# A change to a kernel

A Trainium2 kernel in Tile. Each change is traced through the code before it is run; then its result is given, and at the end why.

## The inputs

The reference program's inputs, by name, type and shape:

~~~text
L0_attn_hidden_states: float32 [2, 1024, 512]
L0_attn_Wq: float32 [512, 1024]
L0_attn_Wk: float32 [512, 1024]
L0_attn_Wv: float32 [512, 2048]
L0_attn_Wg: float32 [512, 2048]
L0_attn_Ws: float32 [512, 1024]
L0_attn_Wo: float32 [2048, 512]
L0_attn_g_norm_weight: float32 [128]
L0_ffn_w_router: float32 [2, 512]
L0_ffn_w_fc: float32 [2, 2048, 512]
L0_ffn_w_proj: float32 [2, 512, 2048]
~~~

## The kernel

This version passes the check below. Parts that the changes do not touch are left out, as marked.

~~~python
from contextlib import ExitStack, nullcontext
import concourse.bass as bass
import concourse.tile as tile
from concourse.ap import dram_disjoint_views
from concourse import mybir
from concourse.bass import ts
from concourse.masks import make_identity
from concourse._compat import with_exitstack
F32 = mybir.dt.float32
AF = mybir.ActivationFunctionType
ALU = mybir.AluOpType
AX = mybir.AxisListType
P = 128
B, T, D = 2, 1024, 512
NT = B * T // P
NBLK = B * T // 512
DC = D // P
NE, HID = 2, 2048
HQ = 512
NHQ = HID // HQ
H, DK, DV, M = 16, 64, 128, 64
HG = 4
NG = H // HG
NPR = HG // 2
NC = T // P
EPS = 1e-5
NSLOT = 17 * P
REGION = NSLOT + P
ROW = D + 4
NOTOK = 1 << 20
def x1_block(blk):
    return (blk + NBLK // 2) % NBLK
NTB = T // P
FIRST = ((2, 4, 2, 4, 1, 4), (4, 4, 4, 2, 2))
LAST = ((4, 4, 4, 2, 2, 1), (4, 4, 4, 2, 1, 1))
NPASS = 6
# ... lines 37 to 51 left out
):
    nc = tc.nc
    PSUM = bass.MemoryType.PSUM
    const = ctx.enter_context(tc.tile_pool(name="const", bufs=1))
    large = ctx.enter_context(tc.tile_pool(name="large", bufs=11))
    sums = ctx.enter_context(tc.tile_pool(name="sums", bufs=6))
    wpool = ctx.enter_context(tc.tile_pool(name="wq", bufs=1))
    work = ctx.enter_context(tc.tile_pool(name="work", bufs=2))
    small = ctx.enter_context(tc.tile_pool(name="small", bufs=3))
    ps2 = ctx.enter_context(tc.tile_pool(name="ps2", bufs=2, space=PSUM))
    ps1 = ctx.enter_context(tc.tile_pool(name="ps1", bufs=1, space=PSUM))
    def token_rows(ph):
        return [large_tile([P, 4, ROW], f"x{ph}_{blk}") for blk in range(NBLK)]
    def large_tile(shape, name):
        return large.tile(shape, F32, tag="big", name=name)
    def sum_tile(shape, name):
        return sums.tile(shape, F32, tag="sum", name=name)
    rows = token_rows(0)
    wrow = wpool.tile([P, P, DC, NE], F32, tag="wq", name="wrow")
# ... lines 71 to 79 left out
    ident = const.tile([P, P], F32, tag="ident", name="ident")
    make_identity(nc, ident)
    ones = const.tile([P, P], F32, tag="ones", name="ones")
    nc.gpsimd.memset(ones, 1.0)
    causal = const.tile([P, NPR, P], F32, tag="causal", name="causal")
# ... lines 85 to 94 left out
    eps = const.tile([P, 1], F32, tag="eps", name="eps")
    nc.gpsimd.memset(eps, EPS)
    warm = const.tile([P, 1], F32, tag="warm", name="warm")
    nc.scalar.activation(warm, eps, AF.Sqrt)
    strict = const.tile([P, P], F32, tag="strict", name="strict")
    nc.gpsimd.tensor_tensor(strict, causal[:, 0, :], ident, ALU.subtract)
    wd = const.tile([P, DC, P], F32, tag="wd", name="wd")
# ... lines 102 to 106 left out
    toki = const.tile([P, NT], mybir.dt.int32, tag="toki", name="toki")
    nc.gpsimd.iota(toki, pattern=[[P, NT]], base=0, channel_multiplier=1)
    tokid = const.tile([P, NT], F32, tag="tokid", name="tokid")
    nc.gpsimd.tensor_copy(tokid, toki)
    tili = const.tile([P, NT], mybir.dt.int32, tag="tili", name="tili")
    nc.gpsimd.iota(tili, pattern=[[P, NT]], base=0, channel_multiplier=0)
    tile0 = const.tile([P, NT], F32, tag="tile0", name="tile0")
    nc.gpsimd.tensor_copy(tile0, tili)
    def number_tokens(rows, blk, to):
        nc.gpsimd.tensor_copy(
            rows[blk][:, :, ROW - 1 : ROW].bitcast(mybir.dt.int32),
            toki[:, ts(to, 4)].unsqueeze(2),
        )
    for blk in range(NBLK):
        number_tokens(rows, blk, x1_block(blk))
    gn = const.tile([P, 1], F32, tag="gn", name="gn")
    nc.sync.dma_start(out=gn, in_=g_norm)
    gnh = const.tile([P, 1], F32, tag="gnh", name="gnh")
    nc.vector.tensor_scalar(gnh, gn, 0.5, None, ALU.mult)
    sk_st = const.tile([P, NPR, 2 * M], F32, tag="sk", name="sk")
    sv_st = const.tile([P, NPR, DV], F32, tag="sv", name="sv")
    nc.gpsimd.memset(sk_st, 0.0)
    sloti = work.tile([P, 2 * P], mybir.dt.int32, tag="e", name="sloti")
    nc.gpsimd.iota(sloti, pattern=[[1, 2 * P]], base=0, channel_multiplier=0)
    slot = work.tile([P, 2 * P], F32, tag="uT", name="slot")
# ... lines 132 to 137 left out
    vg_sums = [tc.dram_tile([P, 2 * 4 * 512], F32, name=f"vgs{g}") for g in range(NG)]
    ks_sums = [tc.dram_tile([P, 2 * 4 * 256], F32, name=f"kss{g}") for g in range(NG)]
    def load_w(src, name):
        t = large_tile([P, src.shape[1]], name)
        nc.sync.dma_start(out=t, in_=src)
        return t
    def layernorm_T(src, rows, xT, b, ph):
        for blk in range(2 * b, 2 * b + 2):
            xT[blk] = large_tile([P, DC, 512], f"xnT{ph}_{blk}")
            for j in range(4):
                nm = f"{ph}_{blk}_{j}"
                xn = work.tile([P, D], F32, tag="xr", name=f"xr{nm}")
# ... lines 150 to 154 left out
                st = small.tile([P, 6], F32, tag="bnst", name=f"bnst{nm}")
                nc.vector.bn_stats(st, x)
                mv = small.tile([P, 2], F32, tag="mv", name=f"mv{nm}")
                nc.vector.bn_aggr(mv, st)
                rstd = small.tile([P, 1], F32, tag="rstd", name=f"rstd{nm}")
# ... lines 160 to 163 left out
                tp = ps1.tile([P, DC, P], F32, tag="tr", name=f"ln{nm}")
# ... lines 165 to 168 left out
    A_TAGS = ("kET", "v", "sg", "msk")
    OP_TAGS = ((ps2, "at"), (ps2, "at"), (ps1, "ok"), (ps1, "ov"))
    def small_t(shape, tag, name, dt=F32, bufs=2):
        return small.tile(shape, dt, tag=tag, name=name, bufs=bufs)
    def load_expert(src, e, ck, name):
        t = large_tile([P, src.shape[2]], name)
        nc.sync.dma_start(
            out=t, in_=src[bass.ds(e * NHQ + ck, 1), :, :].rearrange("o p f -> p (o f)")
        )
        return t
    class Mixture:
        def __init__(self, ph, plan, split):
            self.ph, self.rows, self.split = ph, None, split
            self.passes, self.groups = plan
            self.starts = [sum(self.passes[:j]) for j in range(NPASS)]
            self.e1 = small_t([P, NT], "e1", f"e1{ph}")
            self.run = small_t([P, NT], "run", f"run{ph}")
            self.before = small_t([P, NT], "bef", f"bef{ph}")
            self.pos = small_t([P, NT], "pos", f"pos{ph}", mybir.dt.int32)
            self.own = small_t([P, NPASS], "own", f"own{ph}")
            self.seen = self.ranked = self.done = 0
            self.deferred = not split
        def feed(self):
# ... lines 192 to 194 left out
            st = small.tile([P, 6], F32, tag="bnst", name=f"bnst{nm}")
            V.bn_stats(st, row[:, 0:D])
            V.bn_aggr(row[:, D : D + 2], st)
            prod = work.tile([P, D], F32, tag="xr" if self.split else "sq", name=f"pr{nm}")
# ... lines 199 to 205 left out
        def settle(self):
            while self.done < len(self.groups) and self.seen >= self.ranked + self.groups[self.done]:
                self.rank(self.groups[self.done])
                self.done += 1
        def rank(self, n):
# ... lines 211 to 221 left out
            rp = ps1.tile([P, NT], F32, tag="st", name=f"rp{nm}")
# ... lines 223 to 241 left out
        def count(self, name, *ns):
            total = ps1.tile([P, len(ns)], F32, tag="tr", name=f"{name}p{self.ph}")
            for i, n in enumerate(ns):
                nc.tensor.matmul(
                    total[:, i : i + 1], lhsT=ones, rhs=self.run[:, n - 1 : n],
                    start=True, stop=True,
                )
            return total
# ... lines 250 to 270 left out
        def load_outer(self):
            self.wp0 = load_expert(w_proj, self.ex[0], 0, f"wp{self.ph}_0_0")
        def pick(self):
# ... lines 274 to 276 left out
            one = work.tile([P, n, s], F32, tag="qT", name="one")
# ... lines 278 to 280 left out
            for half in range(2):
                pp = ps2.tile([P, 2, s], F32, tag="at", name=f"pick{half}")
# ... lines 283 to 290 left out
        def normalize(self):
            self.xn = []
            for i in range(self.ranked):
                row = self.rows[0][:, i, :]
                xn = work.tile([P, D], F32, tag=("og", "th")[i // 2], name=f"xn0_{i}")
                nc.vector.tensor_scalar(
                    xn, row[:, 0:D], row[:, D : D + 1], row[:, D + 1 : D + 2],
                    ALU.subtract, ALU.mult,
                )
                self.xn.append(xn)
        def load_tokens(self, ps):
            n = self.passes[ps]
            raw = large_tile([P, n, ROW], f"xs{self.ph}_{ps}")
            nc.sync.dma_start(
                out=raw,
                in_=xs[bass.ds(self.first[ps], n * P), :].rearrange("(j p) f -> p j f", p=P),
            )
            return raw
# ... lines 309 to 372 left out
    def ffn(m, views):
        ph, PASSES = m.ph, m.passes
        first, ex, weight, ready, made = m.first, m.ex, {}, {}, {}
        def weigh_tokens(ps, raw):
            n = PASSES[ps]
            mw = small_t([P, n], "mw", f"mw{ph}_{ps}")
            d = small_t([P, n], "d", f"d{ph}_{ps}")
            nc.vector.tensor_tensor(
                d.unsqueeze(2), raw[:, :, D + 1 : D + 2], raw[:, :, D + 2 : D + 3], ALU.mult
            )
            nc.vector.scalar_tensor_tensor(mw, d, -1.0, d, ALU.mult, ALU.min)
            nc.scalar.activation(mw, mw, AF.Exp)
            nc.vector.tensor_scalar(mw, mw, 2.0, 2.0, ALU.mult, ALU.add)
            nc.vector.reciprocal(mw, mw)
            weight[ps] = mw
        def prepare(ps, raw):
            n = PASSES[ps]
            xT = ready[ps] = large_tile([P, DC, n * P], f"xsT{ph}_{ps}")
            for j in range(n):
                xn = work.tile([P, D], F32, tag="og", name=f"xn{ph}_{ps}_{j}")
# ... lines 393 to 396 left out
                tp = ps1.tile([P, DC, P], F32, tag="tr", name=f"lt{ph}_{ps}_{j}")
# ... lines 398 to 403 left out
        def activate(h, hc, nm, psum=False):
            n = h.shape[-1]
            t = work.tile([P, n], F32, tag="sq", name=f"t{nm}")
            if psum:
                r = work.tile([P, n], F32, tag="th", name=f"r{nm}")
                nc.scalar.activation(r, h, AF.Relu, scale=0.5)
                m.mark_dve = nc.vector.scalar_tensor_tensor(t, h, 0.5, r, ALU.mult, ALU.add)
            else:
                m.mark_dve = nc.vector.scalar_tensor_tensor(t, h, 0.5, h, ALU.mult, ALU.max)
            at = work.tile([P, n], F32, tag=A_TAGS[hc], name=f"a{nm}", bufs=3)
            nc.scalar.activation(at, t, AF.Square)
            return at
        def hidden(ps, ck, xT, wfc, a):
            n = PASSES[ps] * P
            for hc in range(HQ // P):
                nm = f"{ph}_{ps}_{ck}_{hc}"
                hp = ps2.tile([P, n], F32, tag="pj", name=f"hp{nm}")
# ... lines 421 to 429 left out
        def token_sums(ps, xT):
            lo, hi = slice(0, 256), slice(256, 512)
            T = sum_tile([P, 3, 2, 256], f"T{ph}_{ps}")
            b12 = xT[:, 0:2, hi]
            V = nc.vector
            V.tensor_tensor(T[:, 0], b12, xT[:, 0:2, lo], ALU.subtract)
            yield
            V.tensor_tensor(T[:, 1], xT[:, 2:4, hi], T[:, 0], ALU.subtract)
            yield
            V.tensor_tensor(b12, xT[:, 2:4, hi], b12, ALU.subtract)
            yield
            V.tensor_tensor(T[:, 2], xT[:, 2:4, lo], T[:, 1], ALU.subtract)
            ready[ps, "T"] = T[:, 0], T[:, 1], b12, T[:, 2]
        def weight_sums(ps, ck, wfc):
            w = wfc.rearrange("p (k d h) -> p k d h", k=2, d=2)
            lo, hi = slice(0, 256), slice(256, 512)
            S = sum_tile([P, 3, 2, 256], f"S{ph}_{ps}_{ck}")
            a21 = w[:, 0, :, hi]
            G = nc.gpsimd
# ... lines 449 to 455 left out
        def output_sums(ps, ck, wp):
            w = wp.rearrange("p (k q d) -> p k q d", k=2, q=2)
            lo, hi = slice(0, 256), slice(256, 512)
            R = sum_tile([P, 3, 2, 256], f"R{ph}_{ps}_{ck}")
            b12 = w[:, 0, :, hi]
            G = nc.gpsimd
# ... lines 462 to 468 left out
        def unit_sums(ps, ck, q, a):
            nm = f"Q{ph}_{ps}_{ck}_{q}"
            if ck % 2 == 0:
                S = work.tile([P, 4, 256], F32, tag="qT", name=nm)
                S = [S[:, i, :] for i in range(4)]
            else:
                S = []
                for tag in A_TAGS[2 * q : 2 * q + 2]:
                    t = work.tile([P, 2, 256], F32, tag=tag, name=nm + tag, bufs=3)
                    S += [t[:, 0, :], t[:, 1, :]]
            lo, hi = slice(0, 256), slice(256, 512)
            V = nc.vector
# ... lines 481 to 485 left out
        def flush():
            while late:
                late.pop(0)()
        def hidden_fast(ps, ck, xT, T, wfc, S, a, sums):
# ... lines 490 to 492 left out
            for q in range(2):
                nm = f"{ph}_{ps}_{ck}_{q}"
                first, second = ts(q, P), slice(256 + q * P, 256 + (q + 1) * P)
                U = ps2.tile([P, 256], F32, tag="pj", name=f"hU{nm}")
                V = ps2.tile([P, 256], F32, tag="pj", name=f"hV{nm}")
                C = ps1.tile([P, 256], F32, tag="st", name=f"hC{nm}")
                def product(bank, left, right, start):
                    for d in range(2):
                        m.mark = nc.tensor.matmul(
                            bank, lhsT=left[:, d, :], rhs=right[:, d, :],
                            start=start and d == 0, stop=d == 1, skip_group_check=True,
                        )
                def keep(name):
                    t = work.tile([P, 256], F32, tag=name, name=f"{name}{nm}")
                    nc.scalar.copy(t, U)
                    return t
                hA = work.tile([P, 512], F32, tag="oT", name=f"hA{nm}")
                hB = work.tile([P, 512], F32, tag="oT", name=f"hB{nm}")
                product(U, w[:, 0, :, first], xT[:, 0:2, lo], True)
                p1 = keep("rC")
                product(V, S[0][:, :, first], T[0], True)
                product(C, w[:, 1, :, first], xT[:, 2:4, lo], True)
                added = nc.vector.tensor_tensor(hA[:, lo], C, p1, ALU.add)
                with tc.issue_after(added.ins):
                    flush()
                yield
                product(U, S[1][:, :, first], T[1], False)
                u2 = keep("e")
                yield
                product(U, S[2][:, :, first], T[2], False)
# ... lines 523 to 546 left out
        def project_fast(ps, ck, a, S, wp, R, p, raw):
# ... lines 548 to 550 left out
            if ck == 0:
                for i, (pool, tag) in enumerate(OP_TAGS[1:]):
                    p[i] = pool.tile([P, 2, 256], F32, tag=tag, name=f"o{i}_{nm}")
                p["sum"] = large_tile([P, 4, 2, 256], f"osum_{nm}")
            acc = p["sum"]
            def product(bank, left, right, first, last):
                for t in range(2):
                    for q in range(2):
                        nc.tensor.matmul(
                            bank[:, t, :], lhsT=left(q)[:, ts(t, P)], rhs=right(q),
                            start=first and q == 0 and (t == 0 or last),
                            stop=last and q == 1, skip_group_check=True,
                        )
                        yield
            def keep(i, left, right):
                yield from product(p[i], left, right, ck == 0, ck == NHQ - 1)
            def add(i, left, right):
                bank = ps2.tile([P, 2, 256], F32, tag="at", name=f"oa{i}_{nm}")
                yield from product(bank, left, right, True, True)
                if ck == 0:
                    nc.scalar.copy(acc[:, i], bank)
                else:
                    nc.vector.tensor_tensor(acc[:, i], bank, acc[:, i], ALU.add)
# ... lines 574 to 580 left out
        def finish_fast(ps, p, raw):
            V, acc = nc.vector, p["sum"]
            u3 = work.tile([P, 2, 256], F32, tag="th", name=f"ou3{ph}_{ps}")
# ... lines 584 to 601 left out
        def project(ps, ck, a, wp, ops, raw):
            for j in range(PASSES[ps]):
                if ck == 0:
                    pool, tag = OP_TAGS[j]
                    ops.append(pool.tile([P, D], F32, tag=tag, name=f"op{ph}_{ps}_{j}"))
                for hc in range(HQ // P):
                    nc.tensor.matmul(
                        ops[j], lhsT=a[hc][:, ts(j, P)], rhs=wp[:, ts(hc, D)],
                        start=(ck == 0 and hc == 0), stop=(ck == NHQ - 1 and hc == HQ // P - 1),
                    )
                    yield
                if ck == NHQ - 1:
                    y = raw[:, j, 0:D]
                    nc.vector.scalar_tensor_tensor(
                        y, ops[j], weight[ps][:, j : j + 1], y, ALU.mult, ALU.add
                    )
                    send(ps, j, raw)
        def run(steps, n):
            for _ in range(n if steps else 0):
                next(steps, None)
        pending = ending = None
        late = []
        for ps in range(NPASS):
            fast = PASSES[ps] == 4
            ops = {} if fast else []
            for ck in range(NHQ):
# ... lines 628 to 643 left out
                if fast:
                    S, R = weight_sums(ps, ck, wfc), output_sums(ps, ck, wp)
# ... lines 646 to 652 left out
                    S, R = made.pop("S"), made.pop("R")
# ... lines 654 to 697 left out
        for _ in pending:
# ... lines 699 to 704 left out
    class Attention:
        def __init__(self, ph):
            self.ph, self.rows, self.xT = ph, [None] * NBLK, [None] * NBLK
            self.vg, self.ks, self.q, self.o = {}, {}, {}, {}
            self.pe = None
        def norm(self, b):
            return layernorm_T(x1, self.rows, self.xT, b, self.ph)
        def load_rows(self, blk):
            self.rows[blk] = large_tile([P, 4, ROW], f"x{self.ph}_{blk}")
            for j in range(4):
                nc.sync.dma_start(
                    out=self.rows[blk][:, j, 0:D], in_=x1[ts(x1_block(blk) * 4 + j, P), :]
                )
            number_tokens(self.rows, blk, blk)
        def weight_sums(self):
            G = nc.gpsimd
            def sums(b11, b12, b21, b22, T):
                G.tensor_tensor(T[:, 0], b12, b11, ALU.subtract)
                yield
                G.tensor_tensor(T[:, 1], b22, T[:, 0], ALU.subtract)
                yield
                G.tensor_tensor(b12, b22, b12, ALU.subtract)
                yield
                G.tensor_tensor(T[:, 2], b21, T[:, 1], ALU.subtract)
                yield
            def store(to, T, t3):
                nc.sync.dma_start(out=to[:, 0:2], in_=T[:, 0:2])
                nc.sync.dma_start(out=to[:, 2], in_=t3)
                nc.sync.dma_start(out=to[:, 3], in_=T[:, 2])
            def load(j):
                g, d = j // 3, j % 3
                if d == 2:
                    return load_w(w_ks[g], f"kw{g}")
                w = large_tile([P, 4, 512], f"gw{g}_{d}")
                for i, src in enumerate((w_v, w_g)):
                    nc.sync.dma_start(
                        out=w[:, 2 * i : 2 * i + 2, :],
                        in_=src[g].rearrange("p (k d n) -> p k d n", k=2, d=2)[:, :, d, :],
                    )
                return w
            w = None
            for j in range(3 * NG):
                g, d = j // 3, j % 3
                if w is None:
                    w = load(j)
                if d < 2:
                    parts = w[:, 0], w[:, 2], w[:, 1], w[:, 3]
                    to = vg_sums[g].rearrange("p (t d n) -> p t d n", t=4, d=2)[:, :, d, :]
                    T = sum_tile([P, 3, 512], f"G{g}_{d}")
                else:
                    w = w.rearrange("p (k d n c) -> p k d n c", k=2, d=2, n=2)
                    parts = w[:, 0, :, 0], w[:, 0, :, 1], w[:, 1, :, 0], w[:, 1, :, 1]
                    to = ks_sums[g].rearrange("p (t d c) -> p t d c", t=4, d=2)
                    T = sum_tile([P, 3, 2, 256], f"K{g}")
                for i, _ in enumerate(sums(*parts, T)):
                    if i == 3:
                        store(to, T, parts[1])
                    if i == 1:
                        ahead = load(j + 1) if j != 2 and j + 1 < 3 * NG else None
                    yield
                w = ahead
        def load_values_gates(self, b, g):
            nm = f"{b}_{g}"
            sums = vg_sums[g].rearrange("p (h t d n) -> p h t d n", h=2, t=2, d=2)
            T = []
            wv = load_w(w_v[g], f"wv{nm}").rearrange("p (k d n) -> p k d n", k=2, d=2)
            for h in range(2):
                T.append(large_tile([P, 2, 2, 512], f"vgT{h}_{nm}"))
                nc.sync.dma_start(out=T[h], in_=sums[:, h])
                if h == 0:
                    b22 = sum_tile([P, 2, 512], f"wg{nm}")
                    nc.sync.dma_start(
                        out=b22, in_=w_g[g].rearrange("p (k d n) -> p k d n", k=2, d=2)[:, 1]
                    )
            self.vg[b, g] = wv[:, 0], wv[:, 1], b22, T[0][:, 0], T[0][:, 1], T[1][:, 0], T[1][:, 1]
        def load_keys_slots(self, b, g):
            nm = f"{b}_{g}"
            w = w_ks[g].rearrange("p (k d n c) -> p k d n c", k=2, d=2, n=2)
            B = sum_tile([P, 3, 2, 256], f"wks{nm}")
            for k in range(2):
                nc.sync.dma_start(out=B[:, k], in_=w[:, k, :, 0])
            T = large_tile([P, 4, 2, 256], f"ksT{nm}")
            nc.sync.dma_start(out=T, in_=ks_sums[g].rearrange("p (t d c) -> p t d c", t=4, d=2))
            nc.sync.dma_start(out=B[:, 2], in_=w[:, 1, :, 1])
            self.ks[b, g] = B[:, 0], B[:, 1], B[:, 2], T[:, 0], T[:, 1], T[:, 2], T[:, 3]
        def load_queries(self, b, g):
            self.q[b, g] = wpool.tile([P, DC * HG * DK], F32, tag="wq", name=f"wq{b}_{g}")
            nc.sync.dma_start(out=self.q[b, g], in_=w_q[g])
        def load_outputs(self, b, g):
            self.o[b, g] = load_w(w_o[g], f"wo{b}_{g}")
    def attention(att, then, then_steps, weight_steps):
        rows, xT = att.rows, att.xT
        then.rows = rows
        def on_pe(op, *args, **kw):
            with tc.issue_after(att.pe.ins) if att.pe else nullcontext():
                att.pe = op(*args, **kw)
        def product(bank, left, right, start):
            for d in range(2):
                on_pe(
                    nc.tensor.matmul,
                    bank, lhsT=left[:, d], rhs=right[:, d],
                    start=start and d == 0, stop=d == 1, skip_group_check=True,
                )
        def halves(u):
            x = xT[u.blk]
            t0, t1 = (ts(v.c % 4, P) for v in (u, units[u.n + 1]))
            return x[:, 0:2, t0], x[:, 2:4, t0], x[:, 0:2, t1], x[:, 2:4, t1]
        def token_sums(u):
            a11, a12, a21, a22 = halves(u)
            u.S = S = sum_tile([P, 4, 2, P], f"X{u.nm}")
            V = nc.vector
            V.tensor_tensor(S[:, 0], a21, a22, ALU.add)
            V.tensor_tensor(S[:, 1], S[:, 0], a11, ALU.subtract)
            V.tensor_tensor(S[:, 2], a11, a21, ALU.subtract)
            V.tensor_tensor(S[:, 3], a12, S[:, 1], ALU.subtract)
        def values_gates(u):
            pair = u, units[u.n + 1]
            B11, B21, B22, T1, T2, T3, T4 = att.vg[u.b, u.g]
            a11, a12, a21, a22 = halves(u)
            U = ps1.tile([P, 512], F32, tag="ok", name=f"U{u.nm}")
            def keep(bank, tag, name):
                t = work.tile([P, 512], F32, tag=tag, name=f"{name}{u.nm}")
                nc.scalar.copy(t, bank)
                return t
            def out(tag, v):
                return work.tile([P, 512], F32, tag=tag, name=f"{tag}{v.nm}", bufs=3)
            def gate(v, bank, other):
                v.sg = out("sg", v)
                nc.vector.tensor_tensor(v.sg, bank, other, ALU.add)
                th = work.tile([P, HG * DV], F32, tag="th", name=f"th{v.nm}")
                nc.scalar.activation(th, v.sg, AF.Tanh, scale=0.5)
                nc.vector.scalar_tensor_tensor(v.sg, th, 1.0, v.sg, ALU.add, ALU.mult)
            product(U, a11, B11, True)
            p1 = keep(U, "th", "p1")
            token_sums(u)
            yield
            C = ps2.tile([P, 512], F32, tag="pj", name=f"C{u.nm}")
            product(C, a12, B21, True)
            u.v = out("v", u)
            nc.vector.tensor_tensor(u.v, C, p1, ALU.add)
            yield
            V = ps2.tile([P, 512], F32, tag="pj", name=f"V{u.nm}")
            product(V, u.S[:, 0], T1, True)
            p5 = keep(V, "th", "p5")
            product(U, u.S[:, 1], T2, False)
            u2 = keep(U, "xr", "u2")
            yield
            product(V, u.S[:, 3], B22, False)
            gate(u, V, u2)
            yield
            product(U, u.S[:, 2], T3, False)
            gate(pair[1], U, p5)
            yield
            product(U, a22, T4, False)
            pair[1].v = out("v", pair[1])
            nc.scalar.copy(pair[1].v, U)
            yield
        def keys_slots(u):
            pair = u, units[u.n + 1]
            B11, B21, B22, T1, T2, T3, T4 = att.ks[u.b, u.g]
            a11, a12, a21, a22 = halves(u)
            U = ps2.tile([P, 256], F32, tag="pj", name=f"kU{u.nm}")
            def keep(bank, tag):
                t = work.tile([P, 256], F32, tag=tag, name=f"{tag}{u.nm}", bufs=1)
                nc.scalar.copy(t, bank)
                return t
            def key(v):
                v.k = work.tile([P, HG * DK], F32, tag="k", name=f"k{v.nm}")
                return v.k
            def slot(v, bank, other):
                v.E = work.tile([P, HG * M], F32, tag="E", name=f"E{v.nm}", bufs=3)
                nc.vector.tensor_tensor(v.E, bank, other, ALU.add)
                nc.vector.tensor_scalar(v.E, v.E, -32.0, 32.0, ALU.max, ALU.min)
                nc.scalar.activation(v.E, v.E, AF.Exp)
            product(U, a11, B11, True)
            p1 = keep(U, "kp")
            bank = ps2.tile([P, 2, 256], F32, tag="pj", name=f"kV{u.nm}")
            C, V = bank[:, 0], bank[:, 1]
            product(C, a12, B21, True)
            nc.vector.tensor_tensor(key(u), C, p1, ALU.add)
            yield
            product(U, u.S[:, 1], T2, False)
            u2 = keep(U, "ku")
            product(V, u.S[:, 0], T1, False)
            p5 = keep(V, "kv")
            yield
            product(V, u.S[:, 3], B22, False)
            slot(u, V, u2)
            yield
            product(U, u.S[:, 2], T3, False)
            slot(pair[1], U, p5)
            yield
            product(U, a22, T4, False)
            nc.scalar.copy(key(pair[1]), U)
            yield
        def queries(u, prev):
            if u.c % 4:
                u.qT = prev.qT
                return
            u.qT = work.tile([P, NPR, 512], F32, tag="qT", name=f"qT{u.nm}")
            for pr in range(NPR):
                pj = ps2.tile([P, 512], F32, tag="pj", name=f"pq{u.nm}_{pr}")
                for dc in range(DC):
                    c0 = dc * HG * DK + pr * P
                    on_pe(
                    nc.tensor.matmul,
                        pj, lhsT=att.q[u.b, u.g][:, c0 : c0 + P], rhs=xT[u.blk][:, dc, :],
                        start=(dc == 0), stop=(dc == DC - 1),
                    )
                nc.scalar.mul(u.qT[:, pr, :], pj, DK ** -0.5)
        def transpose_keys_slots(u):
            tp = ps1.tile([P, 2 * NPR, P], F32, tag="tr", name=f"tk{u.nm}")
            for pr in range(NPR):
                on_pe(nc.tensor.transpose, tp[:, pr, :], u.k[:, ts(pr, P)], ident)
                on_pe(nc.tensor.transpose, tp[:, NPR + pr, :], u.E[:, ts(pr, P)], ident)
            u.kET = work.tile([P, 2 * NPR, P], F32, tag="kET", name=f"kET{u.nm}", bufs=3)
            nc.scalar.copy(u.kET, tp)
        def masked_products(u, name, lT, rT):
            m = work.tile([P, HG, P], F32, tag="msk", name=f"{name}{u.nm}", bufs=3)
            pp = [
                ps2.tile([P, NPR, P], F32, tag="at", name=f"{name}p{u.nm}_{j}") for j in range(2)
            ]
            for pr in range(NPR):
                for j in range(2):
                    r = slice(j * 64, (j + 1) * 64)
                    on_pe(
                        nc.tensor.matmul,
                        pp[j][:, pr, :], lhsT=lT[r, pr, :], rhs=rT[r, pr, :],
                        start=True, stop=True,
                    )
            for j in range(2):
                nc.vector.tensor_tensor(m[:, ts(j, NPR), :], pp[j], causal[:, 0:NPR, :], ALU.mult)
            return m
        def scores(u):
            u.A = masked_products(
                u, "A", u.kET[:, 0:NPR, :], u.qT[:, :, ts(u.c % 4, P)]
            )
        def running_sum(u, prev):
            u.CT = work.tile([P, NPR, P], F32, tag="CT", name=f"CT{u.nm}")
            for pr in range(NPR):
                nc.vector.tensor_tensor_scan(
                    u.CT[:, pr, :], ones, u.kET[:, NPR + pr, :],
                    prev.CT[:, pr, P - 1 : P] if u.c else 0.0, ALU.mult, ALU.add,
                )
            u.rC = work.tile([P, NPR, P], F32, tag="rC", name=f"rC{u.nm}")
            nc.vector.reciprocal(u.rC, u.CT)
        def slot_scores(u):
            op = ps2.tile([P, NPR, P], F32, tag="at", name=f"ok{u.nm}")
            for pr in range(NPR if u.c else 0):
                on_pe(
                    nc.tensor.matmul, op[:, pr, :], lhsT=sk_st[:, pr, :],
                    rhs=u.qT[:, pr, ts(u.c % 4, P)], start=(pr == 0), stop=False,
                    skip_group_check=True,
                )
            for pr in range(NPR):
                for j in range(2):
                    on_pe(
                        nc.tensor.matmul, op[j * M : (j + 1) * M, pr, :],
                        lhsT=u.E[:, ts(2 * pr + j, M)], rhs=u.A[:, j * NPR + pr, :],
                        start=(u.c == 0), stop=True, skip_group_check=True,
                    )
            u.sT = work.tile([P, NPR, P], F32, tag="sT", name=f"sT{u.nm}", bufs=1)
            nc.vector.tensor_tensor(u.sT, op, u.rC, ALU.mult)
        def slot_softmax(u):
            tp = ps1.tile([P, HG, M], F32, tag="st", name=f"ts{u.nm}")
            for pr in range(NPR):
                on_pe(
                    nc.tensor.transpose,
                    tp[:, 2 * pr : 2 * pr + 2, :].rearrange("p h m -> p (h m)"), u.sT[:, pr, :], ident
                )
            mx = small.tile([P, HG, 1], F32, tag="mx", name=f"mx{u.nm}")
            nc.vector.tensor_reduce(mx, tp, AX.X, ALU.max)
            u.u = work.tile([P, HG, M], F32, tag="e", name=f"e{u.nm}")
            nc.vector.tensor_tensor(u.u, tp, mx.to_broadcast([P, HG, M]), ALU.subtract)
            nc.scalar.activation(u.u, u.u, AF.Exp)
            u.rs = small.tile([P, HG, 1], F32, tag="rs", name=f"rs{u.nm}")
            nc.vector.tensor_reduce(u.rs, u.u, AX.X, ALU.add)
            nc.vector.reciprocal(u.rs, u.rs)
        def update_key_state(u):
            if u.c == NC - 1:
                return
            sp = ps1.tile([P, NPR, 2 * M], F32, tag="st", name=f"skp{u.nm}")
            for pr in range(NPR):
                on_pe(
                    nc.tensor.matmul,
                    sp[:, pr, :], lhsT=u.k[:, ts(pr, P)], rhs=u.E[:, ts(pr, P)],
                    start=True, stop=True,
                )
            for j in range(2):
                r, m = slice(j * DK, (j + 1) * DK), ts(j, M)
                st = sk_st[r, :, m]
                if u.c == 0:
                    nc.vector.tensor_copy(st, sp[r, :, m])
                else:
                    nc.vector.tensor_tensor(st, sp[r, :, m], st, ALU.add)
        def transpose_u(u):
            tp = ps1.tile([P, NPR, P], F32, tag="tr", name=f"tu{u.nm}")
            for pr in range(NPR):
                on_pe(
                    nc.tensor.transpose,
                    tp[:, pr, :], u.u[:, 2 * pr : 2 * pr + 2, :].rearrange("p h m -> p (h m)"), ident
                )
            u.uT = work.tile([P, NPR, P], F32, tag="uT", name=f"uT{u.nm}")
            nc.vector.tensor_tensor(u.uT, tp, u.rC, ALU.mult)
        def slot_weights(u):
            u.Bm = masked_products(u, "B", u.kET[:, NPR:, :], u.uT)
        def state_outputs(u):
            st = ps1.tile([P, 2, NPR, DV], F32, tag="st", name=f"svp{u.nm}")
            u.svp = st[:, 1]
            u.op = ps1.tile([P, NPR, DV], F32, tag="ov", name=f"ov{u.nm}"), st[:, 0]
            for pr in range(NPR if u.c else 0):
                for j in range(2):
                    r = slice(j * M, (j + 1) * M)
                    on_pe(
                        nc.tensor.matmul, u.op[j][:, pr, :], lhsT=u.uT[r, pr, :],
                        rhs=sv_st[r, pr, :], start=(pr == 0), stop=False, skip_group_check=True,
                    )
        def outputs(u):
            def heads(t, j):
                return t.rearrange("p (r j) v -> p j r v", j=2)[:, j]
            for h in range(HG):
                on_pe(
                    nc.tensor.matmul, u.op[h % 2][:, h // 2, :],
                    lhsT=u.Bm[:, h % 2 * NPR + h // 2, :],
                    rhs=u.v[:, ts(h, DV)], start=(u.c == 0), stop=True, skip_group_check=True,
                )
            sq = work.tile([P, HG, DV], F32, tag="sq", name=f"sq{u.nm}")
            for j in range(2):
                nc.scalar.activation(heads(sq, j), u.op[j], AF.Square)
            ms = small.tile([P, HG, 1], F32, tag="ms", name=f"ms{u.nm}")
            nc.vector.tensor_reduce(ms, sq, AX.X, ALU.add)
            nc.vector.tensor_tensor(ms, ms, u.rs, ALU.mult)
            nc.vector.tensor_tensor(ms, ms, u.rs, ALU.mult)
            nc.scalar.activation(ms, ms, AF.Sqrt, bias=eps, scale=1.0 / DV)
            nc.vector.reciprocal(ms, ms)
            nc.vector.tensor_tensor(ms, ms, u.rs, ALU.mult)
            sg = u.sg.rearrange("p (h v) -> p h v", h=HG)
            u.gated = then.gated = nc.gpsimd.tensor_tensor(sg, sg, ms.to_broadcast([P, HG, DV]), ALU.mult)
            u.og = work.tile([P, HG, DV], F32, tag="og", name=f"og{u.nm}")
            for j in range(2):
                nc.vector.tensor_tensor(heads(u.og, j), u.op[j], heads(sg, j), ALU.mult)
        def value_state_products(u):
            if u.c == NC - 1:
                return
            for h in range(HG):
                j = h % 2
                on_pe(
                    nc.tensor.matmul, u.svp[j * M : (j + 1) * M, h // 2, :],
                    lhsT=u.E[:, ts(h, M)], rhs=u.v[:, ts(h, DV)], start=(u.c == 0), stop=True,
                    skip_group_check=True,
                )
        def update_value_state(u):
            if u.c == NC - 1:
                return
            if u.c == 0:
                nc.vector.tensor_copy(sv_st, u.svp)
            else:
                nc.vector.tensor_tensor(sv_st, u.svp, sv_st, ALU.add)
        def transpose_out(u):
            tp = ps1.tile([P, HG, P], F32, tag="tr", name=f"to{u.nm}")
            for h in range(HG):
                on_pe(nc.tensor.transpose, tp[:, h, :], u.og[:, h, :], ident)
            u.oT = work.tile([P, HG, P], F32, tag="oT", name=f"oT{u.nm}")
            nc.scalar.activation(u.oT, tp, AF.Copy, scale=gnh)
        def project_out(u):
            tag = "at" if u.i >= NT - 3 and u.g == NG - 1 else "pj"
            pj = ps2.tile([P, D], F32, tag=tag, name=f"po{u.nm}")
            for h in range(HG):
                on_pe(
                    nc.tensor.matmul,
                    pj, lhsT=u.oT[:, h, :], rhs=att.o[u.b, u.g][:, ts(h, D)],
                    start=(h == 0), stop=(h == HG - 1),
                )
            x = rows[u.blk][:, u.c % 4, 0:D]
            nc.vector.tensor_tensor(x, pj, x, ALU.add)
            if u.g == NG - 1:
                then.feed()
        units = []
        for b in range(B):
            for g in range(NG):
                for c in range(NC):
# ... lines 1086 to 1089 left out
                    u.nm = f"_{g}_{u.i}"
                    u.n = len(units)
                    units.append(u)
        n = len(units)
        norm = att.norm(1)
        ahead = keys = None
        def project_ahead(i):
            nonlocal ahead
            if ahead is None and i % 2 and i + 1 < n:
                ahead = values_gates(units[i + 1])
            if ahead is not None:
                next(ahead)
        for _ in range(4):
            project_ahead(-1)
        for i in range(n + 2):
            cur = units[i] if i < n else None
            mid = units[i - 1] if 1 <= i <= n else None
            old = units[i - 2] if i >= 2 else None
            def project(even, odd):
                if i >= n - 1:
                    next(then_steps)
                for step in (odd if i % 2 else even) if cur else "":
                    if step == "v":
                        project_ahead(i)
                    else:
                        next(keys)
            if cur and i % 2 == 0:
                keys = keys_slots(cur)
            project("k", "v")
            if mid:
                slot_scores(mid)
            project("k", "v")
            if old:
                transpose_out(old)
            if mid:
                slot_softmax(mid)
            project("kvk", "v")
            if mid:
                transpose_u(mid)
                update_key_state(mid)
            project("vk", "v")
            with tc.issue_after(att.pe.ins):
                then.settle()
            if mid:
                slot_weights(mid)
                state_outputs(mid)
                value_state_products(mid)
            if cur:
                transpose_keys_slots(cur)
                running_sum(cur, mid)
                queries(cur, mid)
            project("", "")
            if cur and i % 2 == 0:
                ahead = None
            if mid:
                outputs(mid)
                update_value_state(mid)
                if mid.b == 0 and mid.c < 6 and mid.g < NG - 1:
                    with tc.issue_after(mid.gated.ins):
                        next(weight_steps)
                        next(weight_steps)
            if cur:
                scores(cur)
            if old:
                project_out(old)
            if cur:
                if (cur.b, cur.g) == (0, NG - 1) and cur.c or (cur.b, cur.g, cur.c) == (1, 0, 0):
                    with tc.issue_after(att.pe.ins):
                        next(norm)
                if (cur.b, cur.g) == (0, NG - 1):
                    next(norm)
                if cur.g == 0 and cur.b and cur.c in (1, 2):
                    att.load_rows(2 * cur.b + cur.c - 1)
                if cur.c >= 4 and cur.n + NC < n:
                    v = units[cur.n + NC]
                    if cur.c == 4:
                        att.load_queries(v.b, v.g)
                    elif cur.c == 5:
                        att.load_values_gates(v.b, v.g)
                    elif cur.c == 6:
                        att.load_keys_slots(v.b, v.g)
                    else:
                        att.load_outputs(v.b, v.g)
                if cur.g == NG - 1 and cur.b == B - 1:
                    if cur.c == 1:
                        then.lead_pass()
                    elif cur.c >= 3:
                        with tc.issue_after(mid.gated.ins):
                            next(then_steps)
        then.settle()
    first_mixture = Mixture(0, FIRST, True)
    last_mixture = Mixture(2, LAST, False)
    att = Attention(1)
# ... lines 1183 to 1202 left out
    for _ in norm:
# ... lines 1204 to 1206 left out
    for _ in last_steps:
        pass
def kernel(**inputs):
# ... lines 1210 to 1213 left out
    def columns(w, per):
        return w.reshape(DC, P, -1, per).transpose(2, 1, 0, 3)
# ... lines 1216 to 1234 left out
    for name, v in laid.items():
        v = np.ascontiguousarray(v)
        arrays[f"in_{name}_dram"] = v
        args.append(
            nc.dram_tensor(f"in_{name}_dram", v.shape, mybir.dt.from_np(v.dtype), kind="ExternalInput").ap()
        )
    args.append(nc.dram_tensor("out_0_dram", (NT, P, D), F32, kind="ExternalOutput").ap())
# ... lines 1242 to 1246 left out
~~~

## The check

Each version is built for the chip and then run in the instruction-level simulator with its race detector on. The run must end, and the outputs must be finite and agree with the reference within bounds. A version can fail by a data race, a semaphore race, a deadlock, NaN or inf, wrong values, a read of memory that it has not written, or a refusal by the build. The simulator fills memory that was never written with NaN and refuses most reads of bytes that still belong to an earlier tile. Tile gives a tile its slot at its first write; tiles of one tag take their slots in the order in which the code first writes them, while other ready work may be reordered; a deadlock over slots is found when the kernel is built. The race detector takes semaphore waits and drains, with what follows from them, as order. Queue order serves between TensorE's matmuls and transposes, except in the row-tile case below; on another engine it does not order a compute instruction's write after an earlier compute instruction's read, whatever the distance. It also counts as data races, when nothing orders them, two engines on one PSUM bank and 32-partition quadrant, reads included; two matmuls from different row tiles of one tiling mode into one bank and quadrant; and two Pool instructions in which different Q7 cores both read or both write the same 16 partitions, the cores being counted from each operand's start partition. A wait on an engine's compute instruction covers its earlier compute instructions. Most reads of SBUF or PSUM bytes last written under another tensor's name are refused, padding included.

## Change 1, to the kernel above

~~~diff
--- before.py
+++ after.py
@@ -502,14 +502,14 @@
                             bank, lhsT=left[:, d, :], rhs=right[:, d, :],
                             start=start and d == 0, stop=d == 1, skip_group_check=True,
                         )
-                def keep(name):
-                    t = work.tile([P, 256], F32, tag=name, name=f"{name}{nm}")
+                def keep(name, bufs=2):
+                    t = work.tile([P, 256], F32, tag=name, name=f"{name}{nm}", bufs=bufs)
                     nc.scalar.copy(t, U)
                     return t
                 hA = work.tile([P, 512], F32, tag="oT", name=f"hA{nm}")
                 hB = work.tile([P, 512], F32, tag="oT", name=f"hB{nm}")
                 product(U, w[:, 0, :, first], xT[:, 0:2, lo], True)
-                p1 = keep("rC")
+                p1 = keep(("kp", "kv")[q], 1)
                 product(V, S[0][:, :, first], T[0], True)
                 product(C, w[:, 1, :, first], xT[:, 2:4, lo], True)
                 added = nc.vector.tensor_tensor(hA[:, lo], C, p1, ALU.add)
@@ -733,13 +733,13 @@
                 nc.sync.dma_start(out=to[:, 3], in_=T[:, 2])
             def load(j):
                 g, d = j // 3, j % 3
-                if d == 2:
+                if d == 0:
                     return load_w(w_ks[g], f"kw{g}")
                 w = large_tile([P, 4, 512], f"gw{g}_{d}")
                 for i, src in enumerate((w_v, w_g)):
                     nc.sync.dma_start(
                         out=w[:, 2 * i : 2 * i + 2, :],
-                        in_=src[g].rearrange("p (k d n) -> p k d n", k=2, d=2)[:, :, d, :],
+                        in_=src[g].rearrange("p (k d n) -> p k d n", k=2, d=2)[:, :, d - 1, :],
                     )
                 return w
             w = None
@@ -747,9 +747,9 @@
                 g, d = j // 3, j % 3
                 if w is None:
                     w = load(j)
-                if d < 2:
+                if d > 0:
                     parts = w[:, 0], w[:, 2], w[:, 1], w[:, 3]
-                    to = vg_sums[g].rearrange("p (t d n) -> p t d n", t=4, d=2)[:, :, d, :]
+                    to = vg_sums[g].rearrange("p (t d n) -> p t d n", t=4, d=2)[:, :, d - 1, :]
                     T = sum_tile([P, 3, 512], f"G{g}_{d}")
                 else:
                     w = w.rearrange("p (k d n c) -> p k d n c", k=2, d=2, n=2)
@@ -836,7 +836,6 @@
                 nc.vector.scalar_tensor_tensor(v.sg, th, 1.0, v.sg, ALU.add, ALU.mult)
             product(U, a11, B11, True)
             p1 = keep(U, "th", "p1")
-            token_sums(u)
             yield
             C = ps2.tile([P, 512], F32, tag="pj", name=f"C{u.nm}")
             product(C, a12, B21, True)
@@ -863,13 +862,14 @@
             pair = u, units[u.n + 1]
             B11, B21, B22, T1, T2, T3, T4 = att.ks[u.b, u.g]
             a11, a12, a21, a22 = halves(u)
-            U = ps2.tile([P, 256], F32, tag="pj", name=f"kU{u.nm}")
+            bank = ps2.tile([P, 2, 256], F32, tag="pj", name=f"kU{u.nm}")
+            U, V = bank[:, 0], bank[:, 1]
             def keep(bank, tag):
                 t = work.tile([P, 256], F32, tag=tag, name=f"{tag}{u.nm}", bufs=1)
                 nc.scalar.copy(t, bank)
                 return t
             def key(v):
-                v.k = work.tile([P, HG * DK], F32, tag="k", name=f"k{v.nm}")
+                v.k = work.tile([P, HG * DK], F32, tag="k", name=f"k{v.nm}", bufs=3)
                 return v.k
             def slot(v, bank, other):
                 v.E = work.tile([P, HG * M], F32, tag="E", name=f"E{v.nm}", bufs=3)
@@ -878,15 +878,17 @@
                 nc.scalar.activation(v.E, v.E, AF.Exp)
             product(U, a11, B11, True)
             p1 = keep(U, "kp")
-            bank = ps2.tile([P, 2, 256], F32, tag="pj", name=f"kV{u.nm}")
-            C, V = bank[:, 0], bank[:, 1]
+            token_sums(u)
+            yield
+            C = ps2.tile([P, 256], F32, tag="pj", name=f"kC{u.nm}")
             product(C, a12, B21, True)
             nc.vector.tensor_tensor(key(u), C, p1, ALU.add)
             yield
+            product(V, u.S[:, 0], T1, False)
+            p5 = keep(V, "kv")
+            yield
             product(U, u.S[:, 1], T2, False)
             u2 = keep(U, "ku")
-            product(V, u.S[:, 0], T1, False)
-            p5 = keep(V, "kv")
             yield
             product(V, u.S[:, 3], B22, False)
             slot(u, V, u2)
@@ -919,26 +921,36 @@
                 on_pe(nc.tensor.transpose, tp[:, NPR + pr, :], u.E[:, ts(pr, P)], ident)
             u.kET = work.tile([P, 2 * NPR, P], F32, tag="kET", name=f"kET{u.nm}", bufs=3)
             nc.scalar.copy(u.kET, tp)
-        def masked_products(u, name, lT, rT):
-            m = work.tile([P, HG, P], F32, tag="msk", name=f"{name}{u.nm}", bufs=3)
+        def masked_products(u, v):
+            nm = (u or v).nm
             pp = [
-                ps2.tile([P, NPR, P], F32, tag="at", name=f"{name}p{u.nm}_{j}") for j in range(2)
+                ps2.tile([P, 2, NPR, P], F32, tag="at", name=f"AB{nm}_{j}") for j in range(2)
             ]
-            for pr in range(NPR):
+            def products(i, lT, rT):
+                for pr in range(NPR):
+                    for j in range(2):
+                        r = slice(j * 64, (j + 1) * 64)
+                        on_pe(
+                            nc.tensor.matmul,
+                            pp[j][:, i, pr, :], lhsT=lT[r, pr, :], rhs=rT[r, pr, :],
+                            start=True, stop=True,
+                        )
+            def mask(i, name):
+                m = work.tile([P, HG, P], F32, tag="msk", name=f"{name}{nm}", bufs=3)
                 for j in range(2):
-                    r = slice(j * 64, (j + 1) * 64)
-                    on_pe(
-                        nc.tensor.matmul,
-                        pp[j][:, pr, :], lhsT=lT[r, pr, :], rhs=rT[r, pr, :],
-                        start=True, stop=True,
+                    nc.vector.tensor_tensor(
+                        m[:, ts(j, NPR), :], pp[j][:, i], causal[:, 0:NPR, :], ALU.mult
                     )
-            for j in range(2):
-                nc.vector.tensor_tensor(m[:, ts(j, NPR), :], pp[j], causal[:, 0:NPR, :], ALU.mult)
-            return m
-        def scores(u):
-            u.A = masked_products(
-                u, "A", u.kET[:, 0:NPR, :], u.qT[:, :, ts(u.c % 4, P)]
-            )
+                return m
+            if u:
+                products(0, u.kET[:, NPR:, :], u.uT)
+                state_outputs(u)
+            if v:
+                products(1, v.kET[:, 0:NPR, :], v.qT[:, :, ts(v.c % 4, P)])
+            if u:
+                u.Bm = mask(0, "B")
+            if v:
+                v.A = mask(1, "A")
         def running_sum(u, prev):
             u.CT = work.tile([P, NPR, P], F32, tag="CT", name=f"CT{u.nm}")
             for pr in range(NPR):
@@ -1006,8 +1018,6 @@
                 )
             u.uT = work.tile([P, NPR, P], F32, tag="uT", name=f"uT{u.nm}")
             nc.vector.tensor_tensor(u.uT, tp, u.rC, ALU.mult)
-        def slot_weights(u):
-            u.Bm = masked_products(u, "B", u.kET[:, NPR:, :], u.uT)
         def state_outputs(u):
             st = ps1.tile([P, 2, NPR, DV], F32, tag="st", name=f"svp{u.nm}")
             u.svp = st[:, 1]
@@ -1092,15 +1102,10 @@
                     units.append(u)
         n = len(units)
         norm = att.norm(1)
-        ahead = keys = None
-        def project_ahead(i):
-            nonlocal ahead
-            if ahead is None and i % 2 and i + 1 < n:
-                ahead = values_gates(units[i + 1])
-            if ahead is not None:
-                next(ahead)
-        for _ in range(4):
-            project_ahead(-1)
+        values = None
+        for keys in [keys_slots(units[0])]:
+            for _ in keys:
+                pass
         for i in range(n + 2):
             cur = units[i] if i < n else None
             mid = units[i - 1] if 1 <= i <= n else None
@@ -1109,38 +1114,38 @@
                 if i >= n - 1:
                     next(then_steps)
                 for step in (odd if i % 2 else even) if cur else "":
-                    if step == "v":
-                        project_ahead(i)
-                    else:
-                        next(keys)
+                    steps = keys if step == "k" else values
+                    if steps:
+                        next(steps)
             if cur and i % 2 == 0:
-                keys = keys_slots(cur)
-            project("k", "v")
+                values = values_gates(cur)
+            elif cur:
+                keys = keys_slots(units[i + 1]) if i + 1 < n else None
+            project("v", "kk")
+            if cur:
+                transpose_keys_slots(cur)
+                running_sum(cur, mid)
             if mid:
                 slot_scores(mid)
-            project("k", "v")
+            project("v", "k")
+            if cur:
+                queries(cur, mid)
             if old:
                 transpose_out(old)
             if mid:
                 slot_softmax(mid)
-            project("kvk", "v")
+            project("v", "kvk")
             if mid:
                 transpose_u(mid)
                 update_key_state(mid)
-            project("vk", "v")
+            project("v", "vk")
             with tc.issue_after(att.pe.ins):
                 then.settle()
+            if cur or mid:
+                masked_products(mid, cur)
             if mid:
-                slot_weights(mid)
-                state_outputs(mid)
                 value_state_products(mid)
-            if cur:
-                transpose_keys_slots(cur)
-                running_sum(cur, mid)
-                queries(cur, mid)
-            project("", "")
-            if cur and i % 2 == 0:
-                ahead = None
+            project("", "k")
             if mid:
                 outputs(mid)
                 update_value_state(mid)
@@ -1148,8 +1153,6 @@
                     with tc.issue_after(mid.gated.ins):
                         next(weight_steps)
                         next(weight_steps)
-            if cur:
-                scores(cur)
             if old:
                 project_out(old)
             if cur:
@@ -1165,9 +1168,9 @@
                     if cur.c == 4:
                         att.load_queries(v.b, v.g)
                     elif cur.c == 5:
+                        att.load_keys_slots(v.b, v.g)
+                    elif cur.c == 6:
                         att.load_values_gates(v.b, v.g)
-                    elif cur.c == 6:
-                        att.load_keys_slots(v.b, v.g)
                     else:
                         att.load_outputs(v.b, v.g)
                 if cur.g == NG - 1 and cur.b == B - 1:
~~~

### Trace

1. Hunks in order.
 - `hidden_fast.keep`: takes `bufs`; `p1` leaves tag "rC" for "kp"/"kv" with one buffer.
 - `weight_sums.load` and its loop: the key/slot weights become d=0, values/gates d=1,2.
 - `values_gates`: `token_sums(u)` removed.
 - `keys_slots`: U and V share one "pj" bank, C gets its own; `token_sums` added; two more yields; tag "k" goes from 2 to 3 buffers.
 - `masked_products`: one call computes B for mid and A for cur in two "at" banks, with `state_outputs` inside; `slot_weights` and `scores` disappear.
 - Main loop: keys run one pair ahead, values in the current pair; transposes, running sum and queries move earlier; the two weight loads swap between c=5 and c=6.

2. Generator counts. `values_gates` yields 6 times; an even i gives v,v,v,v (4), an odd i gives v in "kvk" and "vk" (2). `keys_slots` yields 7 times: S made, key, p5, u2, slot u, slot pair, key pair. An odd i gives kk,k,kvk,vk,k = 7. Unit 0 is run out by `for _ in keys`; i=0 and other even trips contain no k. At i=63 `keys = None` and `if steps` skips. No StopIteration arises. `project` is still called five times per trip, so `next(then_steps)` keeps its count.

3. Values before use. At i=0 unit 0 has k and E from the pre-run. v of unit 0 (step 2) and sg (step 4) appear at i=0 and are read at i=1; the partner's sg and v (steps 5, 6) appear at i=1 and are read at i=2. `u.S` is set in `keys_slots` step 1, a trip before `values_gates` reads it. A middle trip: i=31 runs the keys of unit 32, whose token block is in `xT[2]`; the old code also read that block at i=31, through `values_gates(units[32])`.

4. Weights. Does any load precede its store in the code? Each j takes 4 yields with the store at i==3, and each mid.c advances two. The key sums of g+1 are stored at mid.c=1, the gate sums by mid.c=5. The loads follow at cur.c=5 and cur.c=6, the latter in the trip where mid.c=5 has just taken steps 11 and 12. Key weights are needed at c=7, value weights at the next c=0. `d - 1` gives 0 and 1 in both source and destination. The startup that runs the first twelve steps is left out; an interleaved startup load cannot be judged.

5. PSUM accumulation in the new kU bank. `product(U, a11, B11, True)` clears the bank's bits; V's columns are clear, so `product(V, u.S[:, 0], T1, False)` overwrites on d=0 and adds on d=1. The Trainium skill's PSUM page gives exactly this for two groups on disjoint columns with one first flag. U's bits remain set for its later additions. C starts its own bank. The sums U and V are the same products as before, with p5 copied before V receives S3·B22.

6. Combined masks. `[P, 2, NPR, P]` in F32 is 2048 B, one bank. All products there are start and stop, so clearing bits loses no sum. Row tile j writes only `pp[j]`, hence no bank sees two row tiles. With mid absent only index 1 is written and read; with cur absent only index 0. Each DVE mask has one PSUM input and one SBUF input. The "st" order remains ts, skp, rank's rp, svp.

7. Slots of "rC", "k", "kp", "kv". `running_sum(cur)` now writes rC while mid's rC is still wanted: 2 live, 2 buffers. For k at an odd trip: u, its partner and the next u are live, three; the next partner is written in the last project, after `update_key_state(u)`. kp is live from step 1 to 2, kv from 3 to 6, all inside one trip, while `then_steps` at the trip's end use them only between. The remainder of `hidden_fast` is left out; the printed use of p1 ends at `added`.

8. Tag "E", still `bufs=3`. At odd i, mid=u and cur=partner. E(u) is read last in `value_state_products(u)`. E(u') is first written in "kvk" and E(partner') in "vk", ahead of that call. That makes four live in code order. Is it a cycle? The DVE write of E(partner') waits for PE to finish `value_state_products(u)`. PE's chain from there is `masked_products`, `state_outputs`, `value_state_products`; their inputs uT, kET, qT, E(u), v and the released skp all precede the stalled write. `value_state_products` does not need the masks. Step 7, which rewrites U after the stalled DVE read, stands later in the chain. Other ready DVE work may pass. A stall, then, with no cycle.

9. Tag "sum", 6 buffers. X of two pairs now overlaps: X(u) is read until v step 5, X(u') is written at k step 1. wks(g) is last read at c=5 step 5, before the new load; wg(g) at c=6 step 4, before its load. So wks, wg, two X and one or two G/K: at most 6. In the tail, X(62) is needed at i=61 step 3, before X(60)'s last PE read, so a seventh tile there would be a cycle. Live are wks, wg, X(60), X(62); two `then_steps` have run by then. Parts of `ffn` are left out, so how many sum tiles those make is not shown.

10. Tag "big", 11 buffers, b=0, g=1, c=6: two rows, two xT, old T[1], new wv/T0/T1, ksT, wo, one weight ahead: 11. At g=3 a new T[1] may wait for the old one, released at c=7 by PE work that needs no new load. Tag "pj" at an odd trip: kU lives all trip, kC is freed at step 2, and project_out takes that one. At even trips kU is gone before C, V and queries.

11. Space. The growth is one [P,256] F32 buffer, 1024 B. Visible sum: large 11·8256 = 90816; sums 6·6144 = 36864; wq 4096; work 71680 (qT 8192, four A tags 24576, xr/og/th/sq/oT 20480, e/uT/CT/rC 8192, k and E 6144, sT and kp/ku/kv 4096); constants about 7040; small about 1280. That is about 211800 of about 212,800 B. It fits on the printed tiles, with the tiles in left-out code the uncertainty.

12. Remaining places. `queries` reads `att.q` at c=4 before `load_queries` at the end of that trip. u2 in "xr" lives from step 3 to 4 within one even trip, with no norm step between. qT of mid is read in `slot_scores` and the new one takes the second buffer.

13. Forecast. No printed line gives a fault. The riskiest new access is the first write of E(partner') with three E tiles still live; it closes because `value_state_products(u)` depends on nothing behind that write. Tight SBUF and the unseen startup and tail remain as doubts. The version is expected to pass.

Verdict before the run: it passes the check (chance of passing: 70 in 100).

### Result

The version passed the check.

## Why change 1 passed

A near version deadlocked:

~~~text
DeadlockException: Deadlock detected!
Tile rC2_0_0_0_12688 (needed by I-12689, InstTensorCopy from kernel.py::507) is waiting for a slot of tag 'rC' of pool 'work' (bufs=2); all of that tag's slots are held by rC_3_14_12516, rC_3_15_12670.
Tile hU2_0_0_1_12813 (needed by I-12818, InstMatmult from kernel.py::501) is waiting for a slot of tag 'pj' of pool 'ps2' (bufs=2); all of that tag's slots are held by hU2_0_0_0_12681, hV2_0_0_0_12682.
Tile ts_3_14_12702 (needed by I-12703, InstMatmult from kernel.py::800) is waiting for a slot of tag 'st' of pool 'ps1' (bufs=1); all of that tag's slots are held by hC2_0_0_0_12683.
[cut]
~~~

From that version to this one:

~~~diff
--- before.py
+++ after.py
@@ -503,6 +503,6 @@
                             start=start and d == 0, stop=d == 1, skip_group_check=True,
                         )
-                def keep(name):
-                    t = work.tile([P, 256], F32, tag=name, name=f"{name}{nm}")
+                def keep(name, bufs=2):
+                    t = work.tile([P, 256], F32, tag=name, name=f"{name}{nm}", bufs=bufs)
                     nc.scalar.copy(t, U)
                     return t
@@ -510,5 +510,5 @@
                 hB = work.tile([P, 512], F32, tag="oT", name=f"hB{nm}")
                 product(U, w[:, 0, :, first], xT[:, 0:2, lo], True)
-                p1 = keep("rC")
+                p1 = keep(("kp", "kv")[q], 1)
                 product(V, S[0][:, :, first], T[0], True)
                 product(C, w[:, 1, :, first], xT[:, 2:4, lo], True)
~~~

The delicate place is trip i=63. From there `if i >= n - 1: next(then_steps)` runs mixture steps inside `project`. The change moves `running_sum(cur, mid)` ahead of `slot_scores(mid)`, so rC_3_15 is first written while rC_3_14 still awaits its last read in `transpose_u(mid)`. Both "rC" slots are then held.

With `p1 = keep("rC")`, the near version closed a cycle. The copy I-12689 needs rC_3_14 released; that needs `transpose_u`, which needs `slot_softmax` and its tile ts_3_14. The only "st" slot is held by hC2_0_0_0, whose reader `added = nc.vector.tensor_tensor(hA[:, lo], C, p1, ALU.add)` waits for p1. The message names the rC and st holders; the code supplies the links between them.

`p1 = keep(("kp", "kv")[q], 1)` cuts it. At i=63 `keys` is None, and the last `keys_slots` ended at i=61, so those slots wait on nothing later. `added` can run and frees "st".

In the kernel before the change, `running_sum` stood after `transpose_u(mid)`, so rC_3_15 came later than that trip's four preceding projects. The deciding rule is the stated one: slots are taken in code order of first writes, and a deadlock over them is found in the build.

On a chip. No chip run of this version is shown, and a pass in the simulator leaves that open.

The trace in hindsight. The forecast was right, but its riskiest place was the E tag in step 8, not the "rC"–"st" cycle. Step 7 counted both rC buffers live and followed the move of p1 without asking what `keep("rC")` would have met.

Step 7 is false in "`then_steps` at the trip's end use them only between": from i=63 they also run inside `project`, five times a trip, as step 2 counted. The kp/kv finding still holds, since `keys` is None there.

The pass settles for the build and simulator the E stall of step 8, the sum and big counts of steps 9 and 10, and the space of step 11. Steps 4, 7, 9 and 11 left parts open on left-out code.

To carry over. When a tile's first write moves ahead of the previous tile's last read, list every other user of that tag whose code runs between the two, here generator steps inside `project`, and follow each wait through single-buffer PSUM tags for a cycle.
